# A change to a kernel

A Trainium2 kernel in raw Bass. Each change is traced through the code before it is run; then its result is given, and at the end why.

## The inputs

The reference program's inputs, by name, type and shape:

~~~text
x: float32 [8, 56, 128]
ctx_1024: float32 [8, 1500, 128]
g_xattn: float32 [1]
g_ffn: float32 [1]
L0_xattn_w_q: float32 [128, 1024]
L0_xattn_w_k: float32 [128, 1024]
L0_xattn_w_v: float32 [128, 1024]
L0_xattn_w_o: float32 [1024, 128]
L0_ffn_router_w: float32 [128, 14]
L0_ffn_rms_w: float32 [14, 128]
L0_ffn_w1: float32 [14, 128, 256]
L0_ffn_w2: float32 [14, 256, 128]
L0_ffn_rms_w_s: float32 [2, 128]
L0_ffn_w1_s: float32 [2, 128, 256]
L0_ffn_w2_s: float32 [2, 256, 128]
~~~

## The kernel

This version passes the check below. Parts that the changes do not touch are left out, as marked.

~~~python
from contextlib import ExitStack
import concourse.bass as bass
from concourse import mybir
FP32 = mybir.dt.float32
FP32R = mybir.dt.float32r
BF16 = mybir.dt.bfloat16
INT32 = mybir.dt.int32
ACT = mybir.ActivationFunctionType
ALU = mybir.AluOpType
AX = mybir.AxisListType
B, Q, D = 8, 56, 128
KEYS = 1500
HEADS, HEAD = 16, 64
INNER = HEADS * HEAD
ROUTED, SHARED, HIDDEN = 14, 2, 256
EXPERTS = ROUTED + SHARED
TOKENS = B * Q
P = 128
PAIRS = B // 2
ROWS = 2 * Q
SLOT = 64
BANK = 512
KC = 12
KP = KEYS // KC
CHUNKS = INNER // P
GROUPS = HEADS // 4
SCALE = HEAD ** -0.5
MASKED = -10000.0
LN_EPS = 1e-5
RMS_EPS = 1.1920929e-07
GATE_EPS = 1e-9
MASK_FACTOR = 25.0
SCORE_LIMIT = 4900.0
CTX_COLS = KEYS * D // P
GUARD_LIMIT = SCORE_LIMIT ** 2 / (2 * SCALE ** 2 * D * P)
def head_of(group, i):
    return 8 * (group // 2) + 2 * i + group % 2
RING_JOBS = (
# ... lines 39 to 45 left out
RING_BANKS = 4
WARM_PRODUCTS = 38
SPLIT_PRODUCTS = 4
LAST_PRODUCTS = 6
FIRST_PRODUCTS = 6
FOLD_PRODUCTS = 10
WHOLE = [0, 1, 2, EXPERTS - 1]
PARTED = [e for e in range(EXPERTS) if e not in WHOLE]
FULL_SLOTS = 8
PART_SLOTS = 4
SPREAD = 3
GATE_GROUPS = [(3, 4), (4, 5), (5, 7), (7, ROUTED)]
GATE_ROWS = 32
CTX_SLOTS = 4
AHEAD = 6
G_HEAD_STEPS = 4
G_BATCH_STEPS = 1 + HEADS * G_HEAD_STEPS
DVE_MIX = f"C{PAIRS - 1}.0.1"
SPLIT_JOBS = [j for j in RING_JOBS if j[0] in "AP"]
ACT_JOBS = [j for j in RING_JOBS if j in SPLIT_JOBS or (j[0] == "C" and j != DVE_MIX)
            or j in ("K15", "M0", "M1") or (j[0] == "K" and int(j[1:]) % 2 == 0)]
DVE_JOBS = [j for j in RING_JOBS if j in SPLIT_JOBS or j not in ACT_JOBS]
STACK = SLOT + Q
def build(nc, A, out):
    ctx = ExitStack()
    with ctx:
        def sb(name, shape, dt=FP32):
            return ctx.enter_context(nc.sbuf_tensor(name, shape, dt))
        def pb(name, shape, dt=FP32):
            return ctx.enter_context(nc.psum_tensor(name, shape, dt))
        def sem(name):
            return ctx.enter_context(nc.semaphore(name))
        wkq_space = sb("wkq_space", [P, 2 * INNER])
        wkq = wkq_space[:, :].rearrange("p (n w c d) -> p n w c d", n=2, w=2, c=CHUNKS // 2)
# ... lines 80 to 82 left out
        A_hi = sb("A_hi", [P, HEADS, D], FP32R)
        A_lo = sb("A_lo", [P, HEADS, D], FP32R)
        M = wkq_space[:, :].rearrange("p (h d) -> p h d", h=HEADS)
# ... lines 86 to 91 left out
        ctx_headT = sb("ctx_headT", [P, B * Q])
# ... lines 93 to 140 left out
        def first_weights(e):
            if e < SHARED or e in (6, 7):
                stage, place = stage_pair, e % 2
            elif e < 6:
                stage, place = first_stages[0], e - SHARED
            else:
                stage, place = first_stages[e // 4 - 1], e % 4
            return stage[:, place * HIDDEN:(place + 1) * HIDDEN]
        def second_weights(e):
            stage, place = second_stages[PARTED.index(e) // 4], PARTED.index(e) % 4
            return stage[:, place * HIDDEN:(place + 1) * HIDDEN]
# ... lines 152 to 180 left out
        gates = sb("gates", [ROWS, PAIRS, 2 * GATE_ROWS])
        def lay(space, at, rows, n):
            return space[0:rows, at:at + n]
        x1T = xnT[:, :, :].rearrange("p b q -> p (b q)")[:, 0:TOKENS]
        gatesT = ctx_head_space[0:ROUTED, 0:TOKENS]
        gates_parts = ctx_headT_hi[0:2 * GATE_ROWS, :]
        spread = ctx_headT_lo[0:2 * GATE_ROWS, 0:SPREAD * P].rearrange("p (n m) -> p n m", n=SPREAD)
        result = ctx_headT
        key_space = keyproj[:, :, :].rearrange("p h n -> p (h n)")
        prob_space = probs[:, :, :, :].rearrange("p s h k -> p (s h k)")
# ... lines 191 to 201 left out
        def parts(space, n):
            return [space[:, s * 2 * TOKENS:(s + 1) * 2 * TOKENS].rearrange("p (c n) -> p c n", c=2)
                    for s in range(n)]
        hidden_slots = key_space.rearrange("p (s c n) -> p s c n", s=FULL_SLOTS, c=2)
        hi_slots = (parts(A_hi[:, :, :].rearrange("p h d -> p (h d)"), 2)
                    + parts(ctx_hi_space, 1) + parts(probs_hi_space, 1))
        lo_slots = (parts(A_lo[:, :, :].rearrange("p h d -> p (h d)"), 2)
                    + parts(ctx_lo_space, 1) + parts(probs_lo_space, 1))
        def hidden(e):
            return hidden_slots[:, e % FULL_SLOTS, :, :]
        def hidden_part(slots, e):
            return slots[PARTED.index(e) % PART_SLOTS]
        g_max = sb("g_max", [Q, 1])
        g_sum = sb("g_sum", [Q, 1])
        g_inv = sb("g_inv", [Q, 1])
        gates_dram = nc.dram_tensor("gates_dram", [ROUTED, TOKENS], FP32, kind="Internal").ap()
        g_attn_dram = nc.dram_tensor("g_attn_dram", [TOKENS, D], FP32, kind="Internal").ap()
        ring = pb("ring", [P, RING_BANKS, BANK])
        score_ps = pb("score_ps", [P, 2, BANK])
        attn_ps = pb("attn_ps", [P, BANK])
        misc_ps = pb("misc_ps", [P, BANK])
        guard_rows = score_ps[0:1, 1, 0:2 * P]
        first_tiles = (PAIRS - 1) * ROWS
        h_parts = [(range(PAIRS - 1), slice(0, first_tiles), misc_ps),
                   ([PAIRS - 1], slice(first_tiles, TOKENS), attn_ps)]
        def logit_col(t):
            return first_tiles + t * ROUTED
        last_sums = [ring[:, n, 0:TOKENS // 2] for n in range(2)]
        out_sums = score_ps[:, 0, 0:TOKENS]
        gatesT_ps = score_ps[0:2 * GATE_ROWS, 1, 0:TOKENS]
        gate_banks = [misc_ps[:, 0:TOKENS], attn_ps[:, 0:TOKENS], score_ps[:, 1, 0:TOKENS]]
        x1T_ps = score_ps[:, 1, 0:TOKENS]
        halves = [slice(0, TOKENS // 2), slice(TOKENS // 2, TOKENS)]
        names = """wvo_loaded x_loaded ctx_head_loaded ctx_headT_loaded columns_loaded
            w1_shared_loaded w1_pair_loaded w2_shared_loaded w2_whole_loaded g_ctx_loaded
            ctx_headT_hi_ready ctx_headT_lo_ready
            ident_zero ident_ready causal_zero causal_slots causal_ready slots_zero moe_consts_ready
            ring_filled act_drained dve_drained vector_steps
            ln1_var_ready ln1_rstd_ready xn_ready tanh_ready
            scores_ready shifted_ready exp_ready probs_ready attn_done x1_ready
            squares_done guard_max_ready guard_rows_ready guard_ready
            probs_zero ctx_hi_ready ctx_lo_ready
            warm_ready table_loaded h_base_ready h_scale_ready g_h_scale_ready g_h_ready g_moment_steps
            g_hT_filled g_hT_hi_ready g_hT_ready ratio_square_ready
            ratio_ready h_ready hT_filled hT_ready hT_full_ready hT_hi_ready
            logits_filled logits_ready router_exp_ready
            w1_full_ready w1_hi_ready w1_scaled_ready w2_shared_scaled w2_hi_ready w2_split_ready
            hidden_filled hidden_ready hidden_gated hidden_hi_ready hidden_lo_ready
            x1T_filled x1T_ready gates_ready gatesT_filled gates_hi_ready gates_lo_ready gatesT_ready
            spread_ready gate_spread gates_stored
            expert_done half_done result_ready stored
            g_batch_ready g_ctxT_filled g_ctxT_ready g_A_ready
            g_key_filled g_key_ready g_score_filled g_max_ready g_exp_ready g_prob_ready
            g_probT_filled g_probT_ready g_mix_filled g_mix_ready g_out_filled g_vector_steps
            g_stored g_loaded g_x1_ready""".split()
        S = {n: sem(n) for n in names}
        wkq_loaded = [sem(f"wkq_loaded{n}") for n in range(2)]
        ctx_loaded = [sem(f"ctx_loaded{n}") for n in range(B // 2)]
        w1_loaded = [sem(f"w1_loaded{n}") for n in range(3)]
        w2_loaded = [sem(f"w2_loaded{n}") for n in range(3)]
        gates_loaded = [sem(f"gates_loaded{n}") for n in range(len(GATE_GROUPS))]
        def bank_of(job):
            return RING_JOBS.index(job) % RING_BANKS
        def evacuated(job):
            if job in DVE_JOBS:
                return S["dve_drained"], DVE_JOBS.index(job) + 1
            return S["act_drained"], ACT_JOBS.index(job) + 1
        def wait_bank_free(pe, job):
            n = RING_JOBS.index(job)
            if n >= RING_BANKS:
                pe.wait_ge(*evacuated(RING_JOBS[n - RING_BANKS]))
        def wait_filled(eng, job):
            eng.wait_ge(S["ring_filled"], RING_JOBS.index(job) + 1)
        def bank(job, cols=BANK, rows=P):
            return ring[0:rows, bank_of(job), 0:cols]
        def evacuation(job):
            kind = job.rstrip("0123456789.")
            if kind == "xnT":
                return [xnT[:, :, 0:Q]], bank(job, TOKENS).rearrange("p (b q) -> p b q", b=B)
            if kind in "AM":
                g = int(job[1:])
                return ([dst[:, 4 * g:4 * g + 4, :] for dst in {"A": (A_hi, A_lo), "M": (M,)}[kind]],
                        bank(job).rearrange("p (c d) -> p c d", c=4))
            if kind == "K":
                return [keyproj[:, int(job[1:]), :]], bank(job, B * Q)
            if kind == "P":
                g = int(job.split(".")[1])
                src = bank(job, rows=STACK).rearrange("p (c b s) -> p c b s", c=4, b=2)[:, :, :, 0:Q]
                return [dst[:, 4 * g:4 * g + 4, :].rearrange("p c (b q) -> p c b q", b=2)
                        for dst in (probs_hi, probs_lo)], src
            bb, odd = int(job.split(".")[1]), int(job.split(".")[2])
            return ([mixT[:, :, :].rearrange("p (c o) n -> p c o n", o=2)[:, :, odd, bb * Q:bb * Q + Q]],
                    bank(job, 8 * Q).rearrange("p (c q) -> p c q", c=8))
        block = ctx.enter_context(nc.Block())
        @block.sync
        def _(sp):
            def context(n):
                batches = slice(2 * n, 2 * n + 2)
                slots = slice(2 * n % CTX_SLOTS, 2 * n % CTX_SLOTS + 2)
                if 2 * n >= CTX_SLOTS:
                    sp.wait_ge(S["squares_done"], GROUPS + 2 * n + 2 - CTX_SLOTS)
                sp.dma_start(ctx_all[:, slots, :],
                             A["ctx_1024"][batches, :, :].rearrange("b k d -> b (k d)")
                             .rearrange("b (p c) -> p b c", p=P)).then_inc(ctx_loaded[n], 16)
            sp.dma_start(wkq[:, 0, :, :, :], A["wkq"][:, 0, :, :, :]).then_inc(wkq_loaded[0], 16)
            sp.dma_start(ctx_headT[:, :], A["ctx_headT"]).then_inc(S["ctx_headT_loaded"], 16)
            sp.dma_start(x_rows[:, :, :], A["x_rows"]).then_inc(S["x_loaded"], 16)
            sp.dma_start(wkq[:, 1, :, :, :], A["wkq"][:, 1, :, :, :]).then_inc(wkq_loaded[1], 16)
            sp.dma_start(columns[:, :], A["columns"]).then_inc(S["columns_loaded"], 16)
            sp.dma_start(ctx_head[:, :, :], A["ctx_head"]).then_inc(S["ctx_head_loaded"], 16)
            sp.dma_start(stage_pair[:, :], A["w1_shared"].rearrange("p e f -> p (e f)"))\
                .then_inc(S["w1_shared_loaded"], 16)
            sp.dma_start(wvo[:, :, :, :], A["wvo"]).then_inc(S["wvo_loaded"], 16)
            def first_four(n):
                e = (2, 8, 12)[n] - SHARED
                sp.dma_start(first_stages[n][:, :],
                             A["w1"][:, e:e + 4, :].rearrange("p e f -> p (e f)"))\
                    .then_inc(w1_loaded[n], 16)
            def second_four(n):
                e = PARTED[4 * n] - SHARED
                sp.dma_start(second_stages[n][:, :],
                             A["w2"][:, e:e + 4, :, :].rearrange("p e c d -> p (e c d)"))\
                    .then_inc(w2_loaded[n], 16)
            first_four(0)
            context(0)
            sp.wait_ge(S["ctx_lo_ready"], 1)
            first_four(1)
            sp.wait_ge(S["w1_scaled_ready"], SHARED)
            sp.dma_start(stage_pair[:, :], A["w1"][:, 6 - SHARED:8 - SHARED, :].rearrange("p e f -> p (e f)"))\
                .then_inc(S["w1_pair_loaded"], 16)
            context(1)
            sp.dma_start(w2_whole[:, 0:SHARED, :, :], A["w2_shared"]).then_inc(S["w2_shared_loaded"], 16)
            for n in (2, 3):
                sp.dma_start(w2_whole[:, n, :, :], A["w2"][:, WHOLE[n] - SHARED, :, :])\
                    .then_inc(S["w2_whole_loaded"], 16)
            wait_filled(sp, "M3")
            first_four(2)
            second_four(0)
            context(2)
            sp.wait_ge(S["w1_scaled_ready"], 12)
            second_four(1)
            context(3)
            sp.wait_ge(S["w1_scaled_ready"], EXPERTS)
            second_four(2)
            sp.wait_ge(S["gatesT_ready"], 1)
            sp.dma_start(gates_dram, gatesT).then_inc(S["gates_stored"], 16)
            sp.wait_ge(S["gates_stored"], 16)
            for n, (a, z) in enumerate(GATE_GROUPS):
                sp.dma_start(gate_tiles[:, a - SPREAD:z - SPREAD, :], gates_dram[a:z, :].partition_broadcast(P))\
                    .then_inc(gates_loaded[n], 16)
            for n, cols in enumerate(halves):
                sp.wait_ge(S["result_ready"], n + 1)
                sp.dma_start(out[:, cols], result[:, cols]).then_inc(S["stored"], 16)
            sp.wait_ge(S["stored"], 16 * len(halves))
        @block.gpsimd
        def _(pool):
# ... lines 358 to 369 left out
            for s in range(2):
                rows = mask[s * SLOT:(s + 1) * SLOT, :]
                nc.gpsimd.affine_select(out=rows, in_=rows, compare_op=ALU.is_ge, fill=MASKED / SCALE / MASK_FACTOR,
                                        base=0, pattern=[[-1, Q]], channel_multiplier=1)\
                    .then_inc(S["causal_slots"], 1)
# ... lines 375 to 390 left out
            def split_w1(experts):
                for e in experts:
# ... lines 393 to 398 left out
                    else:
                        pool.wait_ge(w1_loaded[0 if e < 6 else e // 4 - 1], 16)
                    nc.gpsimd.tensor_tensor(w1_full[:, :], first_weights(e),
                                            rms_cols[:, e:e + 1].to_broadcast([P, HIDDEN]), ALU.mult)\
# ... lines 403 to 410 left out
            def split_w2(experts):
                for e in experts:
                    n = PARTED.index(e)
                    weights = second_weights(e).rearrange("p (c d) -> p c d", c=2)
                    pool.wait_ge(w2_loaded[n // 4], 16)
                    nc.gpsimd.tensor_copy(w2_hi[:, n, :, :], weights)\
                        .then_inc(S["w2_hi_ready"], 1)
                    pool.wait_ge(S["w2_hi_ready"], n + 1)
                    nc.gpsimd.tensor_tensor(w2_lo[:, n, :, :], weights,
                                            w2_hi[:, n, :, :].bitcast(FP32), ALU.subtract)\
                        .then_inc(S["w2_split_ready"], 1)
            def second_scale(t):
                pool.wait_ge(S["h_base_ready"], t + 1)
                nc.gpsimd.tensor_tensor(h_scale[:, t:t + 1], h_base[:, t:t + 1],
                                        minus_half[:, 0:1], ALU.pow)\
                    .then_inc(S["h_scale_ready"], 1)
# ... lines 427 to 431 left out
            nc.gpsimd.tensor_tensor(ctx_lo[:, :, :], ctx_head[:, :, :],
                                    ctx_hi[:, :, :].bitcast(FP32), ALU.subtract)\
                .then_inc(S["ctx_lo_ready"], 1)
            pool.wait_ge(S["columns_loaded"], 16)
# ... lines 436 to 466 left out
        def _(pe):
            pe.wait_ge(S["warm_ready"], 1)
            def keep_warm(products, dst):
                for _n in range(products):
                    nc.tensor.matmul(dst, warm[:, :], warm[:, :], start=True, stop=True)
            keep_warm(WARM_PRODUCTS, misc_ps[:, 0:P])
            pe.wait_ge(S["ident_ready"], 1)
            def fold(n, kind, left, right):
                groups = (2 * n, 2 * n + 1)
                for g in groups:
                    wait_bank_free(pe, f"{kind}{g}")
                for i in range(4):
                    for g in groups:
                        rows = slice(HEAD * (g % 2), HEAD * (g % 2) + HEAD)
                        c = head_of(g, i) // 2
                        last = nc.tensor.matmul(ring[:, bank_of(f"{kind}{g}"), i * D:(i + 1) * D],
                                                left(rows, c), right(rows, c), start=True, stop=True)
                        if i == 3:
                            last.then_inc(S["ring_filled"], 1)
            def fold_last_keys():
                pe.wait_ge(wkq_loaded[1], 16)
                fold(1, "A", lambda rows, c: wkq[rows, 1, 0, c - 4, :],
                     lambda rows, c: wkq[rows, 1, 1, c - 4, :])
            def fold_values(n):
                if n == 0:
                    pe.wait_ge(S["wvo_loaded"], 16)
                fold(n, "M", lambda rows, c: wvT[rows, c, :], lambda rows, c: wo[rows, c, :])
            pe.wait_ge(wkq_loaded[0], 16)
            for g in range(2):
                for i in range(4):
                    rows = slice(HEAD * g, HEAD * g + HEAD)
                    c = head_of(g, i) // 2
                    last = nc.tensor.matmul(ring[:, bank_of(f"A{g}"), i * D:(i + 1) * D],
                                            wkq[rows, 0, 0, c, :], wkq[rows, 0, 1, c, :],
                                            start=True, stop=True)
                last.then_inc(S["ring_filled"], 1)
            keep_warm(FOLD_PRODUCTS, misc_ps[:, 0:P])
            def project_keys(s):
                job = f"K{s}"
                if s % 4 == 0:
                    pe.wait_ge(*evacuated(f"A{s // 4}"))
                if s == 0:
                    pe.wait_ge(S["ctx_headT_hi_ready"], 1)
                    pe.wait_ge(S["ctx_headT_lo_ready"], 1)
                wait_bank_free(pe, job)
                sums = ring[:, bank_of(job), 0:B * Q]
                nc.tensor.matmul(sums, A_hi[:, s, :], ctx_headT_hi[:, :], start=True, stop=False)
                nc.tensor.matmul(sums, A_hi[:, s, :], ctx_headT_lo[:, :], start=False, stop=False)
                nc.tensor.matmul(sums, A_lo[:, s, :], ctx_headT_hi[:, :], start=False, stop=True)\
                    .then_inc(S["ring_filled"], 1)
            for s in range(4):
                project_keys(s)
            fold_last_keys()
            for s in range(4, 8):
                project_keys(s)
            pe.wait_ge(S["xn_ready"], 1)
            wait_bank_free(pe, "xnT")
            for t in range(PAIRS):
                last = nc.tensor.transpose(ring[:, bank_of("xnT"), t * ROWS:(t + 1) * ROWS],
                                           xn_rows[:, t, :], ident[0:ROWS, 0:ROWS])
            last.then_inc(S["ring_filled"], 1)
# ... lines 528 to 551 left out
            def transpose_probs(t):
                for half in range(2):
# ... lines 554 to 556 left out
                    for i in range(4):
                        h = 8 * half + 2 * i
                        last = nc.tensor.transpose(
                            ring[:, bank_of(job), i * P:(i + 1) * P],
                            probs[:, t % 2, h:h + 2, :].rearrange("p h s -> p (h s)"), ident[:, :])
                    last.then_inc(S["ring_filled"], 1)
                    if t == 0:
                        keep_warm(FIRST_PRODUCTS, misc_ps[:, 0:P])
            def mix_context(t, bb):
                cols = slice(bb * Q, (bb + 1) * Q)
                for n, (weights, moving) in enumerate(((ctx_hi, probs_hi), (ctx_lo, probs_hi),
                                                       (ctx_hi, probs_lo))):
                    for half in range(2):
                        if bb == 0 and n == 0:
                            pe.wait_ge(S["act_drained"], ACT_JOBS.index(f"P{t}.{half}") + 1)
                        if bb == 0 and n == 2:
                            pe.wait_ge(S["dve_drained"], DVE_JOBS.index(f"P{t}.{half}") + 1)
                    for odd in range(2):
                        job = f"C{t}.{bb}.{odd}"
                        if n == 0:
                            wait_bank_free(pe, job)
                        rows = slice(odd * SLOT, odd * SLOT + Q)
                        last = nc.tensor.matmul(ring[:, bank_of(job), 0:8 * Q],
                                                weights[rows, 2 * t + bb, :], moving[rows, :, cols],
                                                start=(n == 0), stop=(n == 2))
                        if n == 2:
                            last.then_inc(S["ring_filled"], 1)
            def transpose_guard():
                pe.wait_ge(S["guard_max_ready"], 1)
                for k in range(2):
                    last = nc.tensor.transpose(guard_rows[:, k * P:(k + 1) * P],
                                               guard_max[:, k:k + 1], ident[:, :])
                last.then_inc(S["guard_rows_ready"], 1)
# ... lines 590 to 604 left out
            def transpose_rows(part, filled):
                tiles, cols, sums = h_parts[part]
                for t in tiles:
                    last = nc.tensor.transpose(sums[:, t * ROWS:(t + 1) * ROWS], h_rows[:, t, :],
                                               ident[0:ROWS, 0:ROWS])
                last.then_inc(filled, 1)
# ... lines 611 to 681 left out
            def router_logits(part):
                pe.wait_ge(S["hT_full_ready"], part + 1)
                for t in h_parts[part][0]:
                    last = nc.tensor.matmul(misc_ps[0:ROWS, logit_col(t):logit_col(t + 1)],
                                            hT[:, t * ROWS:(t + 1) * ROWS], router_w[:, :],
                                            start=True, stop=True)
                return last
            def hidden_products(e, cols=slice(0, TOKENS)):
                pe.wait_ge(S["w1_scaled_ready"], e + 1)
                for c in range(2):
                    hi, lo = (w[:, e, c * P:(c + 1) * P] for w in (w1_hi, w1_lo))
                    sums = ring[:, 2 * (e % 2) + c, cols]
                    nc.tensor.matmul(sums, hi, hT_hi[:, cols], start=True, stop=False)
                    nc.tensor.matmul(sums, hi, hT_lo[:, cols], start=False, stop=False)
                    last = nc.tensor.matmul(sums, lo, hT_hi[:, cols], start=False, stop=True)
                return last
            def next_hidden(e):
                pe.wait_ge(S["hidden_ready"], e - 1)
                hidden_products(e).then_inc(S["hidden_filled"], 1)
            def output_whole(e, sums, cols=slice(0, TOKENS)):
                if e < SHARED:
                    pe.wait_ge(S["w2_shared_scaled"], 1)
                    pe.wait_ge(S["hidden_ready"], e + 1)
                else:
                    pe.wait_ge(S["w2_whole_loaded"], 32)
                    pe.wait_ge(S["hidden_gated"], e - SHARED + 1)
                for c in range(2):
                    last = nc.tensor.matmul(sums, w2_whole[:, WHOLE.index(e), c, :],
                                            hidden(e)[:, c, cols], start=(e in (0, EXPERTS - 1) and c == 0),
                                            stop=(e == EXPERTS - 1 and c == 1))
                return last
            def output_parted(e, sums):
                n = PARTED.index(e)
                hi, lo = (hidden_part(slots, e) for slots in (hi_slots, lo_slots))
                pe.wait_ge(S["w2_split_ready"], n + 1)
                pe.wait_ge(S["hidden_hi_ready"], n + 1)
                for c in range(2):
                    nc.tensor.matmul(sums, w2_hi[:, n, c, :], hi[:, c, :], start=False, stop=False)
                    nc.tensor.matmul(sums, w2_lo[:, n, c, :], hi[:, c, :], start=False, stop=False)
                pe.wait_ge(S["hidden_lo_ready"], n + 1)
                for c in range(2):
                    last = nc.tensor.matmul(sums, w2_hi[:, n, c, :], lo[:, c, :],
                                            start=False, stop=(e == EXPERTS - 2 and c == 1))
                return last
            pe.wait_ge(S["hT_ready"], 1)
# ... lines 727 to 754 left out
            def spread_gates(n):
                nc.tensor.matmul(gate_banks[n], spread[:, n, :], gates_parts, start=True, stop=True)\
                    .then_inc(S["gate_spread"], 1)
            pe.wait_ge(S["spread_ready"], 1)
            pe.wait_ge(S["gates_hi_ready"], 1)
            pe.wait_ge(S["gates_lo_ready"], 1)
            for n in range(2):
                spread_gates(n)
            pe.wait_ge(S["gatesT_ready"], 1)
            spread_gates(2)
            next_hidden(6)
            output_whole(2, out_sums).then_inc(S["expert_done"], 1)
            next_hidden(7)
            for e in range(3, EXPERTS - 1):
                output_parted(e, out_sums).then_inc(S["expert_done"], 1)
                if e + AHEAD - 1 < EXPERTS:
                    next_hidden(e + AHEAD - 1)
            for n, cols in enumerate(halves):
                output_whole(EXPERTS - 1, last_sums[n], cols).then_inc(S["half_done"], 1)
        @block.scalar
        def _(act):
            act.wait_ge(S["warm_ready"], 1)
            nc.scalar.activation(table_probe[:, :], warm[0:1, 0:1], ACT.Exp)\
                .then_inc(S["table_loaded"], 1)
            def evacuate_own(jobs):
                for job in jobs:
                    if job in ACT_JOBS:
                        dst, src = evacuation(job)
                        wait_filled(act, job)
                        nc.scalar.activation(dst[0], src, ACT.Copy).then_inc(S["act_drained"], 1)
            def square_sum(n, column, src):
                if n:
                    act.wait_ge(S["squares_done"], n)
                rows, cols = src.shape[0], src.shape[1]
                nc.scalar.activation(square_junk[0:rows, 0:cols], src, ACT.Square,
                                     accum_out=guard_parts[0:rows, column:column + 1])\
                    .then_inc(S["squares_done"], 1)
            def context_squares(batches):
                for b in batches:
                    act.wait_ge(ctx_loaded[b // 2], 16)
                    square_sum(GROUPS + b, GROUPS + b, ctx_all[:, b % CTX_SLOTS, :])
            def softmax_exp(t, half):
                p = probs[:, t % 2, 8 * half:8 * half + 8, 0:Q]
                act.wait_ge(S["shifted_ready"], 2 * t + half + 1)
                nc.scalar.activation(p, p, ACT.Exp, scale=SCALE).then_inc(S["exp_ready"], 1)
            act.wait_ge(S["ctx_headT_loaded"], 16)
            nc.scalar.activation(ctx_headT_hi[:, :], ctx_headT[:, :], ACT.Copy)\
                .then_inc(S["ctx_headT_hi_ready"], 1)
            evacuate_own(["A0", "A1", "K0", "K2", "A2", "A3"])
            def fold_squares(g):
                act.wait_ge(*evacuated(f"A{g}"))
                square_sum(g, g, A_hi[:, 4 * g:4 * g + 4, :].rearrange("p h d -> p (h d)")
                           .bitcast(FP32))
            evacuate_own(["K4"])
            fold_squares(0)
            evacuate_own(["K6"])
            fold_squares(1)
            evacuate_own(["K8"])
            fold_squares(2)
            fold_squares(3)
            evacuate_own(["K10"])
            context_squares([0])
            evacuate_own(["K12"])
            softmax_exp(0, 0)
            evacuate_own(["K14", "K15", "M0", "M1"])
            act.wait_ge(S["columns_loaded"], 16)
            act.wait_ge(S["table_loaded"], 1)
            nc.scalar.activation(tanh_col[:, :], gate_col[:, :], ACT.Tanh).then_inc(S["tanh_ready"], 1)
            softmax_exp(0, 1)
            for t in range(PAIRS):
                evacuate_own([f"P{t}.{half}" for half in range(2)])
                if t == 0:
                    act.wait_ge(S["w1_scaled_ready"], 6)
                if t == PAIRS - 1:
                    context_squares([7])
                evacuate_own([f"C{t}.{bb}.{odd}" for bb in range(2) for odd in range(2)])
                for half in range(2):
                    if t + 1 < PAIRS:
                        softmax_exp(t + 1, half)
                context_squares([[1, 2], [3, 4], [5, 6], []][t])
            def round_rows(part, filled, ready):
                _tiles, cols, sums = h_parts[part]
                act.wait_ge(filled, part + 1)
                nc.scalar.activation(hT_hi[:, cols], sums[:, cols], ACT.Copy).then_inc(ready, 1)
            round_rows(0, S["hT_filled"], S["hT_hi_ready"])
            act.wait_ge(S["guard_ready"], 1)
            ok = act.value_load(guard_ok[0:1, 0:1], min_val=0, max_val=1)
            with act.If(ok < 1):
                with act.Fori(0, B) as b:
# ... lines 844 to 848 left out
                    nc.scalar.activation(g_ctxT.rearrange("p (k n) -> p k n", k=3),
                                         ring[:, 0:3, 0:4 * KP], ACT.Copy)\
                        .then_inc(S["g_ctxT_ready"], 1)
                    with act.Fori(0, HEADS) as h:
                        n = b * HEADS + h
                        act.wait_ge(S["g_key_filled"], n + 1)
                        nc.scalar.activation(g_key.rearrange("p (k n) -> p k n", k=3),
                                             ring[:, 0:3, 0:4 * KP], ACT.Copy)\
                            .then_inc(S["g_key_ready"], 1)
                        act.wait_ge(S["g_max_ready"], n + 1)
# ... lines 859 to 861 left out
                        nc.scalar.activation(g_probT[:, 0:8, :].rearrange("p c q -> p (c q)"),
                                             score_ps[0:KP, 0, 0:8 * Q], ACT.Copy)
                        nc.scalar.activation(g_probT[:, 8:KC, :].rearrange("p c q -> p (c q)"),
                                             score_ps[0:KP, 1, 0:(KC - 8) * Q], ACT.Copy)\
                            .then_inc(S["g_probT_ready"], 1)
                        act.wait_ge(S["g_mix_filled"], n + 1)
                        nc.scalar.activation(g_mixT[:, :], attn_ps[:, 0:Q], ACT.Copy)\
                            .then_inc(S["g_mix_ready"], 1)
                    act.wait_ge(S["g_vector_steps"], (b + 1) * G_BATCH_STEPS)
# ... lines 871 to 878 left out
            def copy_rows(part):
                _tiles, cols, sums = h_parts[part]
                act.wait_ge(S["hT_ready"], part + 1)
                nc.scalar.activation(hT[:, cols], sums[:, cols], ACT.Copy)\
                    .then_inc(S["hT_full_ready"], 1)
            act.wait_ge(S["table_loaded"], 1)
# ... lines 885 to 890 left out
            def silu(e):
                act.wait_ge(S["hidden_filled"], e + 1)
                if e >= FULL_SLOTS:
                    act.wait_ge(S["expert_done"], e - FULL_SLOTS + 1)
                nc.scalar.activation(hidden(e), ring[:, 2 * (e % 2):2 * (e % 2) + 2, 0:TOKENS],
                                     ACT.Silu).then_inc(S["hidden_ready"], 1)
            def round_hidden(e):
                n = PARTED.index(e)
                act.wait_ge(S["hidden_gated"], e - SHARED + 1)
                if n >= PART_SLOTS:
                    act.wait_ge(S["expert_done"], PARTED[n - PART_SLOTS] + 1)
                nc.scalar.activation(hidden_part(hi_slots, e), hidden(e), ACT.Copy)\
                    .then_inc(S["hidden_hi_ready"], 1)
            for e in range(2):
# ... lines 905 to 909 left out
            act.wait_ge(S["x1T_filled"], 1)
            nc.scalar.activation(x1T, x1T_ps, ACT.Copy).then_inc(S["x1T_ready"], 1)
            silu(3)
            silu(4)
            act.wait_ge(S["gatesT_filled"], 1)
            nc.scalar.activation(gates_parts, gatesT_ps, ACT.Copy).then_inc(S["gates_hi_ready"], 1)
            act.wait_ge(S["w2_split_ready"], 8)
            nc.scalar.activation(gatesT, gatesT_ps[0:ROUTED, :], ACT.Copy)\
                .then_inc(S["gatesT_ready"], 1)
            for e in range(5, 7):
# ... lines 920 to 929 left out
        def _(dve):
            steps = [0]
            def then_wait(instruction):
                steps[0] += 1
                instruction.then_inc(S["vector_steps"], 1)
                dve.wait_ge(S["vector_steps"], steps[0])
            def evacuate_own(jobs):
                for job in jobs:
                    if job in DVE_JOBS:
                        dst, src = evacuation(job)
                        if job in SPLIT_JOBS:
                            dve.wait_ge(S["act_drained"], ACT_JOBS.index(job) + 1)
                            nc.vector.tensor_tensor(dst[1], src, dst[0].bitcast(FP32), ALU.subtract)\
                                .then_inc(S["dve_drained"], 1)
                        else:
                            wait_filled(dve, job)
                            nc.vector.tensor_copy(dst[0], src).then_inc(S["dve_drained"], 1)
            def moments(rows):
                for t in range(PAIRS):
                    last = nc.vector.bn_stats(ln_stats[:, t, :], rows[:, t, :])
                then_wait(last)
                for t in range(PAIRS):
                    last = nc.vector.bn_aggr(ln_mv[:, t, :], ln_stats[:, t, :])
                then_wait(last)
            nc.vector.memset(warm[:, :], 0.0).then_inc(S["warm_ready"], 1)
            dve.wait_ge(S["ctx_headT_hi_ready"], 1)
            nc.vector.tensor_tensor(ctx_headT_lo[:, :], ctx_headT[:, :],
                                    ctx_headT_hi[:, :].bitcast(FP32), ALU.subtract)\
                .then_inc(S["ctx_headT_lo_ready"], 1)
            evacuate_own(["A0"])
            dve.wait_ge(S["x_loaded"], 16)
            moments(x_rows)
            nc.vector.tensor_scalar(ln_var[:, :], ln_mv[:, :, 1], LN_EPS, None, ALU.add)\
                .then_inc(S["ln1_var_ready"], 1)
            evacuate_own(["A1", "K1", "K3"])
            dve.wait_ge(S["ln1_rstd_ready"], 1)
            for t in range(PAIRS):
                last = nc.vector.tensor_scalar(xn_rows[:, t, :], x_rows[:, t, :], ln_mv[:, t, 0:1],
                                               ln_rstd[:, t:t + 1], ALU.subtract, ALU.mult)
            last.then_inc(S["xn_ready"], 1)
            dve.wait_ge(S["slots_zero"], 1)
            dve.wait_ge(S["probs_zero"], 1)
            def half_heads(half):
                return slice(8 * half, 8 * half + 8)
            def per_head(column, half):
                return column[:, half_heads(half)].unsqueeze(2).to_broadcast([P, 8, Q])
            def softmax_shift(t, halves=(0, 1)):
                sums = [score_ps[:, half, 0:8 * Q].rearrange("p (h k) -> p h k", h=8)
                        for half in range(2)]
                for half in halves:
                    dve.wait_ge(S["scores_ready"], 2 * t + half + 1)
                    last = nc.vector.tensor_reduce(row_max[:, half_heads(half)], sums[half], AX.X,
                                                   ALU.max)
                then_wait(last)
                if t >= 2:
                    dve.wait_ge(S["ring_filled"], RING_JOBS.index(f"P{t - 2}.1") + 1)
                for half in halves:
                    nc.vector.tensor_tensor(probs[:, t % 2, half_heads(half), 0:Q], sums[half],
                                            per_head(row_max, half), ALU.subtract)\
                        .then_inc(S["shifted_ready"], 1)
            def softmax_normalise(t, halves=(0, 1)):
                for half in halves:
                    dve.wait_ge(S["exp_ready"], 2 * t + half + 1)
                    last = nc.vector.tensor_reduce(row_sum[:, half_heads(half)],
                                                   probs[:, t % 2, half_heads(half), 0:Q], AX.X, ALU.add)
                then_wait(last)
                heads = slice(8 * halves[0], 8 * halves[-1] + 8)
                then_wait(nc.vector.reciprocal(row_inv[:, heads], row_sum[:, heads]))
                for half in halves:
                    p = probs[:, t % 2, half_heads(half), 0:Q]
                    nc.vector.tensor_tensor(p, p, per_head(row_inv, half), ALU.mult)\
                        .then_inc(S["probs_ready"], 1)
            def first_residual(t):
                dve.wait_ge(S["attn_done"], t + 1)
                nc.vector.scalar_tensor_tensor(out=x1[:, t, :], in0=attn_ps[0:ROWS, 0:D],
                                               scalar=tanh_col[0:ROWS, 0:1], in1=x_rows[:, t, :],
                                               op0=ALU.mult, op1=ALU.add)\
                    .then_inc(S["x1_ready"], 1)
            def second_moments(tiles, after_step=then_wait):
                for t in tiles:
                    last = nc.vector.bn_stats(ln_stats[:, t, :], x1[:, t, :])
                after_step(last)
                for t in tiles:
                    last = nc.vector.bn_aggr(ln_mv[:, t, :], ln_stats[:, t, :])
                after_step(last)
                cols = slice(tiles[0], tiles[-1] + 1)
                return nc.vector.tensor_scalar(h_base[:, cols], ln_mv[:, cols, 1],
                                               1.0 + RMS_EPS, LN_EPS * RMS_EPS, ALU.mult, ALU.add)
            def normalised(t):
                return nc.vector.tensor_scalar(h_rows[:, t, :], x1[:, t, :], ln_mv[:, t, 0:1],
                                               h_scale[:, t:t + 1], ALU.subtract, ALU.mult)
            def subtract_hi(part, hi_ready, ready):
                _tiles, cols, sums = h_parts[part]
                dve.wait_ge(hi_ready, part + 1)
                nc.vector.tensor_tensor(hT_lo[:, cols], sums[:, cols], hT_hi[:, cols].bitcast(FP32),
                                        ALU.subtract).then_inc(ready, 1)
            evacuate_own(["A2", "A3", "K5", "K7", "xnT", "K9"])
            softmax_shift(0, [0])
            evacuate_own(["K11", "K13"])
            softmax_normalise(0, [0])
            softmax_shift(0, [1])
            softmax_normalise(0, [1])
            evacuate_own(["M2", "M3"])
            dve.wait_ge(S["tanh_ready"], 1)
            for t in range(PAIRS):
                evacuate_own([f"P{t}.{half}" for half in range(2)])
                if t + 1 < PAIRS:
                    softmax_shift(t + 1, [0])
# ... lines 1038 to 1112 left out
                def g_then_wait(instruction):
                    g_steps[0] += 1
                    instruction.then_inc(S["g_moment_steps"], 1)
                    dve.wait_ge(S["g_moment_steps"], g_steps[0])
# ... lines 1117 to 1132 left out
            def wide(col):
                return col[:, :].unsqueeze(2).to_broadcast([ROWS, PAIRS, ROUTED])
# ... lines 1135 to 1192 left out
            def subtract_hidden(e):
                n = PARTED.index(e)
                dve.wait_ge(S["hidden_hi_ready"], n + 1)
                if n >= PART_SLOTS:
                    dve.wait_ge(S["expert_done"], PARTED[n - PART_SLOTS] + 1)
                nc.vector.tensor_tensor(hidden_part(lo_slots, e), hidden(e),
                                        hidden_part(hi_slots, e).bitcast(FP32), ALU.subtract)\
                    .then_inc(S["hidden_lo_ready"], 1)
# ... lines 1201 to 1213 left out
    def by_head(w):
        return w.reshape(D, CHUNKS, P).transpose(2, 1, 0)
    def by_chunk(w):
        return w.reshape(CHUNKS, P, D).transpose(1, 0, 2)
    def by_expert(w1):
        return w1.transpose(1, 0, 2)
    def by_expert_chunk(w2):
        return w2.reshape(-1, 2, P, D).transpose(2, 0, 1, 3)
    i = {name: np.asarray(a) for name, a in inputs.items()}
    head = i["ctx_1024"][:, :Q, :]
    rows = head.transpose(1, 0, 2)
# ... lines 1225 to 1240 left out
def kernel(**inputs):
# ... lines 1242 to 1247 left out
    for name, a in layouts(inputs).items():
        a = _np.ascontiguousarray(a)
        arrays[f"in_{name}_dram"] = a
        args[name] = nc.dram_tensor(f"in_{name}_dram", a.shape, _mybir.dt.from_np(a.dtype),
                                    kind="ExternalInput").ap()
    out = nc.dram_tensor("out_0_dram", (D, TOKENS), _mybir.dt.float32, kind="ExternalOutput").ap()
# ... lines 1254 to 1257 left out
~~~

## The check

Each version is built for the chip and then run in the instruction-level simulator with its race detector on. The run must end, and the outputs must be finite and agree with the reference within bounds. A version can fail by a data race, a semaphore race, a deadlock, NaN or inf, wrong values, a read of memory that it has not written, or a refusal by the build. The simulator fills memory that was never written with NaN and refuses most reads of bytes that still belong to an earlier tile. The race detector takes semaphore waits and drains, with what follows from them, as order. Queue order serves between TensorE's matmuls and transposes, except in the row-tile case below; on another engine it does not order a compute instruction's write after an earlier compute instruction's read, whatever the distance. It also counts as data races, when nothing orders them, two engines on one PSUM bank and 32-partition quadrant, reads included; two matmuls from different row tiles of one tiling mode into one bank and quadrant; and two Pool instructions in which different Q7 cores both read or both write the same 16 partitions, the cores being counted from each operand's start partition. A wait on an engine's compute instruction covers its earlier compute instructions. Most reads of SBUF or PSUM bytes last written under another tensor's name are refused, padding included.

## Change 1, to the kernel above

~~~diff
--- before.py
+++ after.py
@@ -239,6 +239,7 @@
             ring_filled act_drained dve_drained vector_steps
             ln1_var_ready ln1_rstd_ready xn_ready tanh_ready
             scores_ready shifted_ready exp_ready probs_ready attn_done x1_ready
+            first_filled first_hi_ready first_lo_ready
             squares_done guard_max_ready guard_rows_ready guard_ready
             probs_zero ctx_hi_ready ctx_lo_ready
             warm_ready table_loaded h_base_ready h_scale_ready g_h_scale_ready g_h_ready g_moment_steps
@@ -255,7 +256,8 @@
             g_probT_filled g_probT_ready g_mix_filled g_mix_ready g_out_filled g_vector_steps
             g_stored g_loaded g_x1_ready""".split()
         S = {n: sem(n) for n in names}
-        wkq_loaded = [sem(f"wkq_loaded{n}") for n in range(2)]
+        wkq_loaded = sem("wkq_loaded")
+        wkq_first_loaded = [sem(f"wkq_first_loaded{g}") for g in range(2)]
         ctx_loaded = [sem(f"ctx_loaded{n}") for n in range(B // 2)]
         w1_loaded = [sem(f"w1_loaded{n}") for n in range(3)]
         w2_loaded = [sem(f"w2_loaded{n}") for n in range(3)]
@@ -274,6 +276,8 @@
             eng.wait_ge(S["ring_filled"], RING_JOBS.index(job) + 1)
         def bank(job, cols=BANK, rows=P):
             return ring[0:rows, bank_of(job), 0:cols]
+        first_fold = attn_ps[:, 0:D]
+        other_heads = bank("A0")[:, D:4 * D].rearrange("p (c d) -> p c d", c=3)
         def evacuation(job):
             kind = job.rstrip("0123456789.")
             if kind == "xnT":
@@ -303,10 +307,12 @@
                 sp.dma_start(ctx_all[:, slots, :],
                              A["ctx_1024"][batches, :, :].rearrange("b k d -> b (k d)")
                              .rearrange("b (p c) -> p b c", p=P)).then_inc(ctx_loaded[n], 16)
-            sp.dma_start(wkq[:, 0, :, :, :], A["wkq"][:, 0, :, :, :]).then_inc(wkq_loaded[0], 16)
-            sp.dma_start(ctx_headT[:, :], A["ctx_headT"]).then_inc(S["ctx_headT_loaded"], 16)
+            for g in range(2):
+                rows = slice(HEAD * g, HEAD * g + HEAD)
+                sp.dma_start(wkq[rows, 0, :, :, :], A["wkq"][rows, 0, :, :, :])\
+                    .then_inc(wkq_first_loaded[g], 16)
             sp.dma_start(x_rows[:, :, :], A["x_rows"]).then_inc(S["x_loaded"], 16)
-            sp.dma_start(wkq[:, 1, :, :, :], A["wkq"][:, 1, :, :, :]).then_inc(wkq_loaded[1], 16)
+            sp.dma_start(wkq[:, 1, :, :, :], A["wkq"][:, 1, :, :, :]).then_inc(wkq_loaded, 16)
             sp.dma_start(columns[:, :], A["columns"]).then_inc(S["columns_loaded"], 16)
             sp.dma_start(ctx_head[:, :, :], A["ctx_head"]).then_inc(S["ctx_head_loaded"], 16)
             sp.dma_start(stage_pair[:, :], A["w1_shared"].rearrange("p e f -> p (e f)"))\
@@ -484,28 +490,32 @@
                         if i == 3:
                             last.then_inc(S["ring_filled"], 1)
             def fold_last_keys():
-                pe.wait_ge(wkq_loaded[1], 16)
+                pe.wait_ge(wkq_loaded, 16)
                 fold(1, "A", lambda rows, c: wkq[rows, 1, 0, c - 4, :],
                      lambda rows, c: wkq[rows, 1, 1, c - 4, :])
             def fold_values(n):
                 if n == 0:
                     pe.wait_ge(S["wvo_loaded"], 16)
                 fold(n, "M", lambda rows, c: wvT[rows, c, :], lambda rows, c: wo[rows, c, :])
-            pe.wait_ge(wkq_loaded[0], 16)
             for g in range(2):
+                pe.wait_ge(wkq_first_loaded[g], 16)
                 for i in range(4):
                     rows = slice(HEAD * g, HEAD * g + HEAD)
                     c = head_of(g, i) // 2
-                    last = nc.tensor.matmul(ring[:, bank_of(f"A{g}"), i * D:(i + 1) * D],
-                                            wkq[rows, 0, 0, c, :], wkq[rows, 0, 1, c, :],
+                    sums = ring[:, bank_of(f"A{g}"), i * D:(i + 1) * D] if g or i else first_fold
+                    last = nc.tensor.matmul(sums, wkq[rows, 0, 0, c, :], wkq[rows, 0, 1, c, :],
                                             start=True, stop=True)
+                    if g == 0 and i == 0:
+                        last.then_inc(S["first_filled"], 1)
                 last.then_inc(S["ring_filled"], 1)
             keep_warm(FOLD_PRODUCTS, misc_ps[:, 0:P])
             def project_keys(s):
                 job = f"K{s}"
-                if s % 4 == 0:
+                if s % 4 == 0 and s or s == 1:
                     pe.wait_ge(*evacuated(f"A{s // 4}"))
                 if s == 0:
+                    pe.wait_ge(S["first_hi_ready"], 1)
+                    pe.wait_ge(S["first_lo_ready"], 1)
                     pe.wait_ge(S["ctx_headT_hi_ready"], 1)
                     pe.wait_ge(S["ctx_headT_lo_ready"], 1)
                 wait_bank_free(pe, job)
@@ -773,6 +783,7 @@
                 output_whole(EXPERTS - 1, last_sums[n], cols).then_inc(S["half_done"], 1)
         @block.scalar
         def _(act):
+            act.dma_start(ctx_headT[:, :], A["ctx_headT"]).then_inc(S["ctx_headT_loaded"], 16)
             act.wait_ge(S["warm_ready"], 1)
             nc.scalar.activation(table_probe[:, :], warm[0:1, 0:1], ACT.Exp)\
                 .then_inc(S["table_loaded"], 1)
@@ -800,7 +811,12 @@
             act.wait_ge(S["ctx_headT_loaded"], 16)
             nc.scalar.activation(ctx_headT_hi[:, :], ctx_headT[:, :], ACT.Copy)\
                 .then_inc(S["ctx_headT_hi_ready"], 1)
-            evacuate_own(["A0", "A1", "K0", "K2", "A2", "A3"])
+            act.wait_ge(S["first_filled"], 1)
+            nc.scalar.activation(A_hi[:, 0, :], first_fold, ACT.Copy)\
+                .then_inc(S["first_hi_ready"], 1)
+            wait_filled(act, "A0")
+            nc.scalar.activation(A_hi[:, 1:4, :], other_heads, ACT.Copy).then_inc(S["act_drained"], 1)
+            evacuate_own(["A1", "K0", "K2", "A2", "A3"])
             def fold_squares(g):
                 act.wait_ge(*evacuated(f"A{g}"))
                 square_sum(g, g, A_hi[:, 4 * g:4 * g + 4, :].rearrange("p h d -> p (h d)")
@@ -813,13 +829,13 @@
             fold_squares(2)
             fold_squares(3)
             evacuate_own(["K10"])
-            context_squares([0])
             evacuate_own(["K12"])
             softmax_exp(0, 0)
             evacuate_own(["K14", "K15", "M0", "M1"])
             act.wait_ge(S["columns_loaded"], 16)
             act.wait_ge(S["table_loaded"], 1)
             nc.scalar.activation(tanh_col[:, :], gate_col[:, :], ACT.Tanh).then_inc(S["tanh_ready"], 1)
+            context_squares([0])
             softmax_exp(0, 1)
             for t in range(PAIRS):
                 evacuate_own([f"P{t}.{half}" for half in range(2)])
@@ -956,7 +972,12 @@
             nc.vector.tensor_tensor(ctx_headT_lo[:, :], ctx_headT[:, :],
                                     ctx_headT_hi[:, :].bitcast(FP32), ALU.subtract)\
                 .then_inc(S["ctx_headT_lo_ready"], 1)
-            evacuate_own(["A0"])
+            dve.wait_ge(S["first_hi_ready"], 1)
+            nc.vector.tensor_tensor(A_lo[:, 0, :], first_fold, A_hi[:, 0, :].bitcast(FP32),
+                                    ALU.subtract).then_inc(S["first_lo_ready"], 1)
+            dve.wait_ge(S["act_drained"], ACT_JOBS.index("A0") + 1)
+            nc.vector.tensor_tensor(A_lo[:, 1:4, :], other_heads, A_hi[:, 1:4, :].bitcast(FP32),
+                                    ALU.subtract).then_inc(S["dve_drained"], 1)
             dve.wait_ge(S["x_loaded"], 16)
             moments(x_rows)
             nc.vector.tensor_scalar(ln_var[:, :], ln_mv[:, :, 1], LN_EPS, None, ALU.add)\
~~~

### Trace

1. The hunks, in order:
   - Names: adds semaphores `first_filled`, `first_hi_ready`, `first_lo_ready`.
   - `wkq_loaded` becomes one semaphore, and `wkq_first_loaded[0..1]` is new.
   - Views: `first_fold` is `attn_ps[:, 0:128]`; `other_heads` is bank A0, columns 128..511, as `[128, 3, 128]`.
   - SP: the first wkq load is split into partitions 0..63 and 64..127. The ctx_headT load leaves SP.
   - PE: fold A0 product i=0 goes to `attn_ps`. The waits of `project_keys` change.
   - ACT: issues the ctx_headT DMA. Evacuation of A0 is split in two. `context_squares([0])` moves behind the tanh.
   - DVE: the subtraction for A0 is split in two.

2. Semaphores and names. The names list holds 104 entries before and 107 after, and the separate lists go from 16 to 17. The total is about 124 against the 256 that the Trainium skill gives per NeuronCore. `bank` is defined just above `other_heads`, and `attn_ps` above both. The printed users of `wkq_loaded` are the SP load and `fold_last_keys`, both rewritten to the scalar name. No stale index remains in the printed code.

3. Split wkq load. `wkq[rows, 0, :, :, :]` has shape `[64, 2, 4, 128]` on both sides, assuming the DRAM layout that the old slice already required. Could PE read a half that has not landed?
   - g=0 reads rows 0..63 after `pe.wait_ge(wkq_first_loaded[0], 16)`.
   - g=1 reads rows 64..127 after the wait on `[1]`.
   - Each semaphore has one DMA adding 16, so no other transfer can meet the wait.
   - `fold_last_keys` reads n=1 after `wkq_loaded` reaches 16.
   - M later overwrites this space. Its evacuations wait for `ring_filled` counts of M products that PE issues after all A products, and a wait on PE covers its earlier instructions. Ordered.

4. ctx_headT from ACT. `act.dma_start(ctx_headT...)` is the first ACT instruction, adding 16 to `ctx_headT_loaded`. ACT waits for 16 before the `ctx_headT_hi` copy. DVE reads `ctx_headT` only after `ctx_headT_hi_ready`, so it follows by transitivity. The Trainium skill lists ACT as an HWDGE issuer for plain DMAs. `result` shares this tensor but is written at the very end.

5. PE fold by hand.
   - g=0, i=0: `g or i` is 0, so the output is `first_fold`, and `first_filled` goes to 1.
   - g=0, i=1..3: outputs go to ring bank 0, columns 128..511. The last adds 1 to `ring_filled`.
   - g=1, i=0..3: outputs go to bank 1, columns 0..511, and `ring_filled` becomes 2.
   
   `head_of(0, 0) // 2` is 0, and the slot is 4·0+0 = 0, so `A_hi[:, 0, :]` is the right destination. The products with i=1..3 belong to slots 1..3, matching `A_hi[:, 1:4, :]`. Do different row tiles meet in one bank? Row tile 0 writes attn_ps and bank 0; row tile 64 writes bank 1. They do not. `keep_warm` goes to misc_ps.

6. Is unwritten PSUM read in bank 0, columns 0..127? `other_heads` starts at column 128. The next tenant of bank 0 is K2, taking the ring order as A0, A1, K0..K3, as PE issues them (the list itself is left out). K2 writes columns 0..447 with `start=True` and reads back 448. The skipped columns are written before any printed read.

7. ACT against DVE and PE on the new banks.
   - ACT waits for `first_filled` ≥ 1 and copies attn_ps into `A_hi[:, 0, :]`, giving `first_hi_ready` = 1.
   - DVE waits for that, then reads attn_ps and `A_hi[:, 0, :]`, writing `A_lo[:, 0, :]`. ACT and DVE therefore do not overlap in attn_ps.
   - ACT meanwhile reads bank 0 after `ring_filled` ≥ 1, so PE's products there have finished. PE is then in bank 1, misc_ps or later banks.
   - DVE waits for `act_drained` ≥ `ACT_JOBS.index("A0") + 1`, which is 1 with A0 first, then reads bank 0.
   - ACT then takes A1 in bank 1 on `ring_filled` ≥ 2.

   No bank has two engines in it at once. Each DVE subtraction has one PSUM input and one SBUF input, within the limit that the Trainium skill gives. The destinations are SBUF slices; shapes are 128 columns and `[128, 3, 128]` on both sides.

8. Drain counts. The manual copy adds 1 to `act_drained`, and `evacuate_own(["A1", ...])` follows, so the order A0, A1, K0, K2, A2, A3 is unchanged. On DVE the manual subtraction adds the first `dve_drained`, then A1, K1, K3. Both counts keep one increment per job.

9. `project_keys` condition `s % 4 == 0 and s or s == 1`:
   - s=0: `0` or False, so no drain wait. It takes `first_hi_ready`, `first_lo_ready` and both ctx_headT waits, and reads only slot 0 of A_hi and A_lo.
   - s=1: waits for `evacuated("A0")`, that is `dve_drained` ≥ 1, which follows both DVE subtractions and ACT's copy of slots 1..3.
   - s=2, 3: covered by s=1 on the same queue.
   - s=4: evaluates to 4, waiting for A1. s=8: A2. s=12: A3.
   
   K0 takes bank 2 and K1 bank 3, both first uses; K2 waits for A0's drain. Nothing is read early.

10. Next writer of attn_ps. `attention_out` is partly left out, but it follows `project_keys(0)` on PE, where `first_hi_ready` and `first_lo_ready` have been waited for. Both reads of `first_fold` are over before any later product there, and the first_fold matmul itself is covered through ACT's wait.

11. `fold_squares(0)` reads all four slots of `A_hi` on ACT, two of whose writers are now separate ACT instructions. `act.wait_ge(*evacuated("A0"))` means `dve_drained` ≥ 1, reached after DVE waited for `act_drained` ≥ 1. That covers the earlier slot-0 copy as well. Read after write is ordered.

12. The moved `context_squares([0])`: it waits for `ctx_loaded[0]` ≥ 16 and `squares_done` ≥ 4, then makes 5. `fold_squares(0..3)` still precede it. `context_squares([1, 2])` next waits for 5. Could SP starve? `context(0)` is issued with no wait in front of it. `context(2)` needs `squares_done` ≥ 6 and reuses slots 0 and 1; batches 0 and 1 provide 6 by the end of t=0. The t=0 wait for `w1_scaled_ready` ≥ 6 needs the shared weights and `first_four(0)`, both issued before any SP wait. No cycle. `square_junk`'s declaration is left out, but it was in use on both sides of the new position, from the folds to batch 7.

13. Startup cycle check: PE needs `warm_ready` from DVE, which is DVE's first instruction. DVE then waits for the ACT copy of ctx_headT, which needs only ACT's own DMA and `warm_ready`. ACT waits for `first_filled`, which needs PE and one SP DMA. PE waits for `first_lo_ready` only after issuing A0 and A1. The chain is acyclic.

14. No fault was found. The riskiest new access is K0's early read of slot 0 together with the borrowed attn_ps bank. It closes with `pe.wait_ge(S["first_lo_ready"], 1)`, backed by the s == 1 wait for the remaining slots. The forecast is a pass; the residue lies in the unseen ring list and aliases.

Verdict before the run: it passes the check (chance of passing: 92 in 100).

### Result

The version passed the check. It also gave the right result on a Trainium2 chip.

## Why change 1 passed

A near version failed with a data race:

~~~text
PsumBankConflict: PSUM bank conflict (core 0): Activation READ(ring) and the earlier PE WRITE(ring) both use PSUM bank 0, partitions 0-31, and nothing orders them: the earlier instruction is PE instruction #42 and engine Activation is only synchronized with PE instructions through #39.
Prior Instruction I-357 :  PE Matmult out=[dt.float32@ring_set+384:[[2048, 128], [1, 128]]] in=[dt.float32@wkq_space_set+896:[[2048, 64], [1, 128]], dt.float32@wkq_space_set+384:[[2048, 64], [1, 128]]] start_tensor_calc=True stop_tensor_calc=True tile_size=(64, 128) tile_position=(0, 0)  update:S[ring_filled]++1
[cut]
~~~

From that version to this one:

~~~diff
--- before.py
+++ after.py
@@ -277,4 +277,5 @@
         def bank(job, cols=BANK, rows=P):
             return ring[0:rows, bank_of(job), 0:cols]
+        first_fold = attn_ps[:, 0:D]
         other_heads = bank("A0")[:, D:4 * D].rearrange("p (c d) -> p c d", c=3)
         def evacuation(job):
@@ -502,6 +503,6 @@
                     rows = slice(HEAD * g, HEAD * g + HEAD)
                     c = head_of(g, i) // 2
-                    last = nc.tensor.matmul(ring[:, bank_of(f"A{g}"), i * D:(i + 1) * D],
-                                            wkq[rows, 0, 0, c, :], wkq[rows, 0, 1, c, :],
+                    sums = ring[:, bank_of(f"A{g}"), i * D:(i + 1) * D] if g or i else first_fold
+                    last = nc.tensor.matmul(sums, wkq[rows, 0, 0, c, :], wkq[rows, 0, 1, c, :],
                                             start=True, stop=True)
                     if g == 0 and i == 0:
@@ -812,5 +813,5 @@
                 .then_inc(S["ctx_headT_hi_ready"], 1)
             act.wait_ge(S["first_filled"], 1)
-            nc.scalar.activation(A_hi[:, 0, :], bank("A0", D), ACT.Copy)\
+            nc.scalar.activation(A_hi[:, 0, :], first_fold, ACT.Copy)\
                 .then_inc(S["first_hi_ready"], 1)
             wait_filled(act, "A0")
@@ -973,5 +974,5 @@
                 .then_inc(S["ctx_headT_lo_ready"], 1)
             dve.wait_ge(S["first_hi_ready"], 1)
-            nc.vector.tensor_tensor(A_lo[:, 0, :], bank("A0", D), A_hi[:, 0, :].bitcast(FP32),
+            nc.vector.tensor_tensor(A_lo[:, 0, :], first_fold, A_hi[:, 0, :].bitcast(FP32),
                                     ALU.subtract).then_inc(S["first_lo_ready"], 1)
             dve.wait_ge(S["act_drained"], ACT_JOBS.index("A0") + 1)
~~~

The weak point is the early drain of one head. `first_filled` fires after A0's i=0 product, while PE still has i=1..3 to write to ring bank 0. Here that product alone goes to `attn_ps` through `if g or i else first_fold`. ACT and DVE read `first_fold`, ordered by `first_filled` and `first_hi_ready`, in a bank PE has left. Bank 0 is read only after `wait_filled(act, "A0")`. `pe.wait_ge(S["first_lo_ready"], 1)` holds K0 until both reads are over, so every later `attn_ps` write on PE comes after them.

The near version put i=0 in bank 0 too. Its message names PE #42, the write to `ring_set+384` that increments `ring_filled`: A0's i=3, columns 384..511. ACT was synchronized only through #39, which fits 38 warm products plus i=0. The ACT read is likely the `bank("A0", D)` copy of columns 0..127; the printed message does not show it. Disjoint columns do not help: the check, and the PSUM page of the Trainium skill, go by bank and 32-partition quadrant, and there the page says a collision raises a hardware error. DVE's `bank("A0", D)` read would also have shared bank 0 with PE's products and ACT's `other_heads` read; no run shows that conflict.

The trace in hindsight. The forecast was right. Step 7, with step 5's placement of i=0 in attn_ps and i=1..3 in bank 0, decided it, and step 10 closed the next write. No step's conclusion is false, but step 10 calls `attention_out` partly left out when no line of it is printed; its order rests on the printed PE code up to K0. The recount agrees: 104 names to 107, separate semaphores 16 to 17, 124 in all; `act_drained` and `dve_drained` 1 for A0; `squares_done` 6 for `context(2)`. Step 6 took the ring order from PE's issue order, since RING_JOBS is left out. Step 12 took `square_junk` and the `w1_scaled_ready` work from partly left-out code. The pass settles these doubts for the simulated run, and the right result on the chip shows that run came out sound there.

To carry over. When a change drains part of a PSUM bank early, check whether TensorE still has products for the same bank and quadrant after the semaphore that releases the reader; disjoint columns do not separate them, a different bank does.
